# A change to a kernel

A Trainium2 kernel in raw Bass. Each change is traced through the code before it is run; then its result is given, and at the end why.

## The inputs

The reference program's inputs, by name, type and shape:

~~~text
L0_attn_x: float32 [1, 2048, 512]
L0_attn_Win: float32 [64, 512]
L0_attn_bin: float32 [64]
L0_attn_ln1_w: float32 [4, 64]
L0_attn_ln1_b: float32 [4, 64]
L0_attn_phz_re: float32 [4, 64]
L0_attn_phz_im: float32 [4, 64]
L0_attn_lc_re: float32 [4, 64]
L0_attn_lc_im: float32 [4, 64]
L0_attn_sc_lin: float32 [4, 64]
L0_attn_ln2_w: float32 [4, 64]
L0_attn_ln2_b: float32 [4, 64]
L0_attn_W1: float32 [4, 256, 64]
L0_attn_b1: float32 [4, 256]
L0_attn_W2: float32 [4, 64, 256]
L0_attn_b2: float32 [4, 64]
L0_attn_lnl_w: float32 [64]
L0_attn_lnl_b: float32 [64]
L0_attn_Wout: float32 [512, 64]
L0_attn_bout: float32 [512]
L0_ffn_codebook: float32 [8192, 8]
L0_ffn_idx_gate: int32 [1376, 64]
L0_ffn_idx_up: int32 [1376, 64]
L0_ffn_idx_down: int32 [512, 172]
~~~

## The kernel

This version passes the check below. Parts that the changes do not touch are left out, as marked.

~~~python
from contextlib import ExitStack
import numpy as np
import concourse.bass as bass
from concourse import mybir
# ... lines 5 to 10 stand in the diff
EPS = 1e-5
TINY = 1e-30
LN1_W, LN1_B, SC_LIN, LN2_W, LN2_B, B2, PHZ_RE, PHZ_IM, LC_RE, LC_IM, B1 = range(11)
PER_LAYER = 12
COS_C, SIN_C, DECAY, STATE0, B1P = 12, 13, 14, 15, 16
LAYER_COLS = 18
def build(nc, a, out):
    L, D = a["L0_attn_ln1_w"].shape
    T, V = a["L0_attn_x"].shape[1:]
    FF = a["L0_attn_W1"].shape[1]
    CB, CS = a["L0_ffn_codebook"].shape
    INNER = a["L0_ffn_idx_gate"].shape[0]
    C = 512
    NC = T // C
    NT = T // P
    TPC = C // P
    KT = V // P
    FK = FF // P
    FULL = INNER // P
# ... lines 30 to 41 stand in the diff
        def sem(name):
            return ctx.enter_context(nc.semaphore(name))
        bank = [ctx.enter_context(nc.psum_tensor(f"bank{i}", [P, 512], F32)) for i in range(8)]
# ... lines 45 to 71 stand in the diff
            lay = at("lay", [P, LAYER_COLS])
            tab = at("tab", [P, L, C])
            tab_l = at("tab_l", [P, C])
            cosp = at("cosp", [P, L, 10])
            sinp = at("sinp", [P, L, 10])
            small = at("small", [P, 12, L])
            sgn = at("sgn", [P, 1])
# ... lines 79 to 87 left out
            w2_in = at("w2_in", [D, L, FF])
            win_in = at("win_in", [D, V])
            wout_in = at("wout_in", [P, KT, D])
            w1t_all = at("w1t_all", [D, L, FF])
            w2t_all = at("w2t_all", [P, L, FK, D])
            w1t = at("w1t", [D, FF])
            w2t = at("w2t", [P, FK, D])
# ... lines 95 to 136 stand in the diff
                for half in range(2):
                    sp.dma_start(rows[n:NL:PER_LAYER, half * D:(half + 1) * D], a[name]).then_inc(s["rows_in"], 16)
            for k in range(FK):
                sp.dma_start(rows[B1 + k:NL:PER_LAYER, :], a["L0_attn_b1"][:, k * P:(k + 1) * P]).then_inc(s["rows_in"], 16)
# ... lines 141 to 151 stand in the diff
            sp.wait_ge(s["stored"], 16 * NT)
        @block.gpsimd
        def _(pool):
            pool.memset(ident[:, :], 0.0).then_inc(s["consts_made"], 1)
            pool.memset(perm[:, :], 0.0).then_inc(s["consts_made"], 1)
            pool.memset(dup_ident[:, :], 0.0).then_inc(s["consts_made"], 1)
            pool.wait_ge(s["consts_made"], 3)
            pool.affine_select(out=ident[:, :], in_=ident[:, :], compare_op=ALU.not_equal, fill=1.0, base=0,
                               pattern=[[-1, P]], channel_multiplier=1).then_inc(s["masks_made"], 1)
            for base, m in ((-D, perm), (D, perm), (0, dup_ident), (-D, dup_ident)):
                if base == D or (base == -D and m is dup_ident):
# ... lines 163 to 188 stand in the diff
                act.dma_start(x[:, c * TPC:(c + 1) * TPC, :], x_in[:, c * TPC:(c + 1) * TPC, :]).then_inc(s[f"x_in{c}"], 16)
            act.dma_start(win_in[:, :], a["L0_attn_Win"]).then_inc(s["w_in"], 16)
            act.dma_start(w1_in[:, :, :], a["L0_attn_W1"].rearrange("l (k p) d -> p (l k) d", p=P)).then_inc(s["w_in"], 16)
            act.dma_start(w2_in[:, :, :], a["L0_attn_W2"].rearrange("l d f -> d l f")).then_inc(s["w_in"], 16)
            act.dma_start(wout_in[:, :, :], a["L0_attn_Wout"].rearrange("(k p) d -> p k d", p=P)).then_inc(s["w_in"], 16)
            act.dma_start(bout_row[:, :], a["L0_attn_bout"].rearrange("(o v) -> o v", o=1)).then_inc(s["bout_in"], 16)
            def keep_x(t):
                act.wait_ge(s["turned_x"], t + 1)
                c = t // TPC
                if c >= 2:
                    act.wait_ge(s["h_sum"], c - 1)
                act.activation(xt[:, c % 2 * 2:c % 2 * 2 + 2, :, (t % TPC) * P:(t % TPC + 1) * P],
                               bank[4 + t % 4][:, :].rearrange("p (a b n) -> p a b n", a=2, b=2), ACT.Copy).then_inc(s["x_kept"], 1)
# ... lines 202 to 212 left out
            act.wait_ge(s["cols_made"], 1)
            keep_h(0)
            for c in range(2, NC):
                for t in range(c * TPC, (c + 1) * TPC):
# ... lines 217 to 227 stand in the diff
                               w2t_all[:, bass.ds(l, 1), :, :].rearrange("p o k d -> p (o k d)"), ACT.Copy).then_inc(s["w_copied"], 1)
                for c in range(NC):
                    act.wait_ge(s["centred"], l * 2 * NC + c + 1)
                    act.activation(sq[:, c, :], bank[c][:, :], ACT.Square).then_inc(s["squared"], 1)
                for c in range(NC):
                    act.wait_ge(s["averaged"], l * 2 * NC + c + 1)
                    root(rs[:, c, :], bank[4 + c][:, :]).then_inc(s["rooted"], 1)
# ... lines 235 to 245 left out
                for c in range(NC):
                    act.wait_ge(s["spread"], l * NC + c + 1)
                    for k in range(FK):
                        last = act.activation(ff[:, c, k, :], bank[4 * k + c][:, :], ACT.Silu, bias=lay[:, B1P + k:B1P + k + 1])
                    last.then_inc(s["ff_made"], 1)
            for c in range(NC):
                act.wait_ge(s["centred"], L * 2 * NC + c + 1)
                act.activation(sq[0:D, c, :], bank[c][0:D, :], ACT.Square).then_inc(s["squared"], 1)
            for c in range(NC):
                act.wait_ge(s["averaged"], L * 2 * NC + c + 1)
                root(rs[0:D, c, :], bank[4 + c][0:D, :]).then_inc(s["rooted"], 1)
            def keep_x1(t):
                act.wait_ge(s["x1_turned"], t + 1)
                act.activation(x1t_hi[:, :, t * P:(t + 1) * P], bank[4 + t % 4][:, :].rearrange("p (k n) -> p k n", k=KT),
                               ACT.Copy).then_inc(s["x1_hi"], 1)
            for t in range(NT + 2):
                if t < NT:
                    act.wait_ge(s["aggregated"], t + 1)
# ... lines 264 to 288 stand in the diff
        @block.tensor
        def _(pe):
            def mm(dst, lhs, rhs, start=True, stop=True):
                return pe.matmul(dst, lhs, rhs, start=start, stop=stop)
            pe.wait_ge(s["masks_made"], 1)
            pe.wait_ge(s["rows_in"], 16 * ROW_DMAS)
            pe.transpose(bank[0][:, 0:ROWS], rows[:, :], ident[0:ROWS, 0:ROWS]).then_inc(s["turned_w"], 1)
            def turn_x(t):
                if t % TPC == 0:
                    pe.wait_ge(s[f"x_in{t // TPC}"], 16)
                if t >= 4:
                    pe.wait_ge(s["x_kept"], t - 3)
                for k in range(KT):
                    last = pe.transpose(bank[4 + t % 4][:, k * P:(k + 1) * P], x[:, t, k * P:(k + 1) * P], ident[:, :])
                last.then_inc(s["turned_x"], 1)
            def h_in(c):
# ... lines 305 to 308 left out
                for k in range(KT):
                    last = mm(bank[c][0:D, :], wint[:, k, :], xt[:, c % 2 * 2 + k // 2, k % 2, :], k == 0, k == KT - 1)
# ... lines 311 to 314 left out
            for half in range(2):
                for n in range(4):
                    m = half * 4 + n
                    last = pe.transpose(bank[1 + half][0:D, n * P:(n + 1) * P], w1_in[:, m, :], ident[:, :])
                last.then_inc(s["turned_w"], 1)
            for m in range(L * FK):
                last = pe.transpose(bank[3][:, m * D:(m + 1) * D], w2_in[:, m // FK, (m % FK) * P:(m % FK + 1) * P], ident[0:D, 0:D])
            last.then_inc(s["turned_w"], 1)
            pe.wait_ge(s["w_kept"], 2)
            for k in range(KT):
                last = pe.transpose(bank[1][:, k * D:(k + 1) * D], win_in[:, k * P:(k + 1) * P], ident[0:D, 0:D])
            last.then_inc(s["turned_w"], 1)
            for k in range(KT):
                last = pe.transpose(bank[2][0:D, k * P:(k + 1) * P], wout_in[:, k, :], ident[:, :])
# ... lines 329 to 332 left out
            pe.wait_ge(s["w_kept"], 5)
            for m in range(L * FK):
                last = mm(bank[0][:, m:m + 1], w1t_all[:, m // FK, (m % FK) * P:(m % FK + 1) * P], cols[0:D, m // FK, LN2_B:LN2_B + 1])
            last.then_inc(s["b1_sum"], 1)
            mm(bank[3][0:1, :], last_cols[0:D, 1:2], woutt[0:D, :]).then_inc(s["bout_sum"], 1)
            h_in(0)
            for c in range(2, NC):
                for t in range(c * TPC, (c + 1) * TPC):
                    turn_x(t)
# ... lines 342 to 347 stand in the diff
                for c in range(NC):
                    pe.wait_ge(s["h_made"], l * NC + c + 1)
                    mm(bank[c][:, :], centre[:, :], h[:, c * C:(c + 1) * C]).then_inc(s["centred"], 1)
                for c in range(NC):
                    pe.wait_ge(s["squared"], l * 2 * NC + c + 1)
                    mm(bank[4 + c][:, :], mean_p[:, :], sq[:, c, :]).then_inc(s["averaged"], 1)
                pe.wait_ge(s["layer_cols"], l + 1)
                for c in range(NC):
                    if c < NC - 1:
                        pe.wait_ge(s["scanned"], l * NC + c + 1)
                        mm(bank[4 + c][:, 0:1], turn[:, :], g[:, c, C - 1:C]).then_inc(s["rotated"], 1)
# ... lines 359 to 367 left out
                for c in range(NC):
                    pe.wait_ge(s["normed2"], l * NC + c + 1)
                    for k in range(FK):
                        last = mm(bank[4 * k + c][:, :], w1t[:, k * P:(k + 1) * P], g[0:D, c, :])
                    last.then_inc(s["spread"], 1)
                for c in range(NC):
                    pe.wait_ge(s["ff_made"], l * NC + c + 1)
                    for k in range(FK):
                        last = mm(bank[c][0:D, :], w2t[:, k, :], ff[:, c, k, :], k == 0, k == FK - 1)
# ... lines 377 to 383 left out
            def turn_x1(t):
# ... lines 385 to 387 left out
                for k in range(KT):
                    last = pe.transpose(bank[4 + t % 4][:, k * P:(k + 1) * P], x[:, t, k * P:(k + 1) * P], ident[:, :])
                last.then_inc(s["x1_turned"], 1)
            pe.wait_ge(s["last_normed"], NC)
            for t in range(NT + 3):
                if t < NT:
                    if t >= 4:
                        pe.wait_ge(s["x_added"], t - 3)
                    mm(bank[t % 4][:, :], hn[:, t * P:(t + 1) * P], woutt[:, :]).then_inc(s["attn_out"], 1)
                if t >= 3:
                    turn_x1(t - 3)
            def exact3(dst, w, v, start, stop):
# ... lines 400 to 444 stand in the diff
            def link(ins):
                chained[0] += 1
                ins.then_inc(s["link"], 1)
# ... lines 448 to 453 stand in the diff
            v.memset(hn[D:D + 1, :], 1.0)
            v.memset(sgn[0:D, :], 1.0)
            v.memset(sgn[D:P, :], -1.0)
# ... lines 457 to 459 left out
            link(v.memset(tabq[D:P, :, 0:1], 1.0))
            v.wait_ge(s["masks_made"], 5)
            v.tensor_scalar(centre[:, 0:D], ident[0:D, 0:D], -1.0 / D, None, ALU.add)
            v.tensor_scalar(centre[:, D:P], ident[0:D, 0:D], -1.0 / D, None, ALU.add).then_inc(s["means_made"], 1)
# ... lines 464 to 474 left out
            link(v.tensor_scalar(S[4], S[2], TINY, None, ALU.is_lt))
            link(v.reciprocal(S[1], S[0]))
            v.tensor_tensor(S[5], re, S[1], ALU.mult)
            link(v.tensor_tensor(S[6], im, S[1], ALU.mult))
            link(tt(S[0], S[5], S[3], ALU.mult))
            v.tensor_tensor(S[6], S[6], S[3], ALU.mult)
            link(tt(S[5], S[0], S[4], ALU.add))
# ... lines 482 to 487 stand in the diff
            v.tensor_copy(w1t_all[:, 2:4, :].rearrange("d l f -> d (l f)"), bank[2][0:D, :]).then_inc(s["w_kept"], 1)
            v.wait_ge(s["turned_w"], 4)
            v.tensor_copy(w2t_all[:, :, :, :].rearrange("p l k d -> p (l k d)"), bank[3][:, :]).then_inc(s["w_kept"], 1)
            v.wait_ge(s["turned_w"], 5)
            v.tensor_copy(wint[:, :, :].rearrange("p k d -> p (k d)"), bank[1][:, 0:KT * D]).then_inc(s["w_kept"], 1)
            v.wait_ge(s["turned_w"], 6)
            v.tensor_copy(woutt[0:D, :], bank[2][0:D, :]).then_inc(s["w_kept"], 1)
            v.wait_ge(s["phase_sqrt"], 1)
            tt(S[9], S[2], S[8], ALU.mult).then_inc(s["mag_made"], 1)
# ... lines 497 to 527 left out
            tt(cols[:, :, SIN_C], sinp[:, :, 9], sg, ALU.mult)
            tt(S[0], cols[:, :, LC_RE], tab[:, :, 1], ALU.mult)
            link(tt(S[1], cols[:, :, LC_IM], tabq[:, :, 1], ALU.mult))
            link(tt(S[4], S[0], S[1], ALU.subtract))
            tt(cols[:, :, STATE0], S[4], sg, ALU.mult)
# ... lines 533 to 545 stand in the diff
                v.wait_ge(s["lay_kept"], l + 1)
                v.tensor_scalar(turn_a[:, :], perm[:, :], lay[:, SIN_C:SIN_C + 1], None, ALU.mult).then_inc(s["turn_begun"], 1)
                v.tensor_scalar(scale_add[:, :], dup_ident[:, :], lay[:, SC_LIN:SC_LIN + 1], None, ALU.mult)
                v.wait_ge(s["turn_begun"], l + 1)
                v.scalar_tensor_tensor(turn[:, :], ident[:, :], lay[:, COS_C:COS_C + 1], turn_a[:, :], ALU.mult, ALU.add
                                       ).then_inc(s["layer_cols"], 1)
                for c in range(NC):
                    v.wait_ge(s["rooted"], l * 2 * NC + c + 1)
                    tt(xn[:, c, :], bank[c][:, :], rs[:, c, :], ALU.mult).then_inc(s["normed"], 1)
                for c in range(NC):
                    v.wait_ge(s["silu_made"], l * NC + c + 1)
                    tt(xn[:, c, :], sq[:, c, :], tab_l[:, :], ALU.mult).then_inc(s["turned_back"], 1)
# ... lines 558 to 576 left out
                    v.scalar_tensor_tensor(hc, bank[c][0:D, :], lay[0:D, B2:B2 + 1], hc, ALU.add, ALU.add).then_inc(s["h_made"], 1)
# ... lines 578 to 581 left out
            def measure(t, n):
                v.bn_stats(stats[:, t, :], x[:, t, :]).then_inc(s["stats_made"], 1)
                v.wait_ge(s["stats_made"], n + 1)
                v.bn_aggr(mv[:, t, :], stats[:, t, :]).then_inc(s["aggregated"], 1)
            def normalize(t, n, signal):
                v.wait_ge(s["rstd_made"], n + 1)
                v.tensor_scalar(x[:, t, :], x[:, t, :], mv[:, t, 0:1], rstd[:, t:t + 1], ALU.subtract, ALU.mult).then_inc(s[signal], 1)
            def keep_lo(t):
                v.wait_ge(s["x1_hi"], t + 1)
                tt(x1t_lo[:, :, t * P:(t + 1) * P], bank[4 + t % 4][:, :].rearrange("p (k n) -> p k n", k=KT),
                   x1t_hi[:, :, t * P:(t + 1) * P].bitcast(F32), ALU.subtract).then_inc(s["x1_lo"], 1)
            for t in range(NT + 4):
                if t < NT:
                    v.wait_ge(s["attn_out"], t + 1)
                    tt(x[:, t, :], x[:, t, :], bank[t % 4][:, :], ALU.add).then_inc(s["x_added"], 1)
                    v.wait_ge(s["x_added"], t + 1)
                    measure(t, t)
                if 1 <= t <= NT:
# ... lines 600 to 637 stand in the diff
        "L0_ffn_idx_gate", "L0_ffn_idx_up", "L0_ffn_idx_down"]
def kernel(**inputs):
    import concourse.bacc as bacc
# ... lines 641 to 647 left out
    shape = inputs["L0_attn_x"].shape
# ... lines 649 to 652 left out
~~~

## The check

Each version is built for the chip and then run in the instruction-level simulator with its race detector on. The run must end, and the outputs must be finite and agree with the reference within bounds. A version can fail by a data race, a semaphore race, a deadlock, NaN or inf, wrong values, a read of memory that it has not written, or a refusal by the build. The simulator fills memory that was never written with NaN and refuses most reads of bytes that still belong to an earlier tile.

## Change 1, to the kernel above

~~~diff
--- before.py
+++ after.py
@@ -5,6 +5,7 @@
 F32 = mybir.dt.float32
 F32R = mybir.dt.float32r
 I32 = mybir.dt.int32
+U16 = mybir.dt.uint16
 ALU = mybir.AluOpType
 ACT = mybir.ActivationFunctionType
 P = 128
@@ -30,12 +31,22 @@
     REST = INNER - FULL * P
     JG = V // CS
     JD = P // CS
+    JH = JG // 2
+    JP = JG + JH
+    GROUPS = JP // JD
+    QUADS = JP // 4
+    TILES = FULL + 1
+    LOW = 512
+    LT = LOW // P
+    HIGH = CB // LOW
+    AHEAD = 2
     NL = L * PER_LAYER
     LNL_W, LNL_B, BIN, ROWS = NL, NL + 1, NL + 2, NL + 3
     x_in = a["L0_attn_x"][0].rearrange("(t p) v -> p t v", p=P)
     y_out = out[0].rearrange("(t p) v -> p t v", p=P)
     ctx = ExitStack()
     attn_ctx = ExitStack()
+    parts = nc.dram_tensor("index_parts", (TILES, 2, JP, P), U16).ap()
     with ctx:
         def sb(name, shape, dt=F32, where=ctx):
             return where.enter_context(nc.sbuf_tensor(name, shape, dt))
@@ -45,27 +56,34 @@
         x = sb("x", [P, NT, V])
         x1t_hi = sb("x1t_hi", [P, KT, T], F32R)
         ident = sb("ident", [P, P])
-        stage_gate = [sb(f"stage_gate{b}", [P, V]) for b in range(2)]
-        stage_up = [sb(f"stage_up{b}", [P, V]) for b in range(2)]
+        stage_gate = [sb(f"stage_gate{b}", [P, V // 2]) for b in range(2)]
         stage_down = [sb(f"stage_down{b}", [P, KT, P]) for b in range(2)]
-        idx_gate = [sb(f"idx_gate{b}", [P, JG], I32) for b in range(2)]
-        idx_up = [sb(f"idx_up{b}", [P, JG], I32) for b in range(2)]
+        idx_gate = [sb(f"idx_gate{b}", [P, JH], I32) for b in range(2)]
         idx_down = [sb(f"idx_down{b}", [P, KT, JD], I32) for b in range(2)]
         stats = sb("stats", [P, NT, 6])
         mv = sb("mv", [P, NT, 2])
         rstd = sb("rstd", [P, NT])
         eps = sb("eps", [P, 1])
-        hn = sb("hn", [D + 1, T])
-        woutt = sb("woutt", [D + 1, V])
+        book = [sb(f"book{p}", [P, LT, CS * HIGH], F32R) for p in range(2)]
+        adder = sb("adder", [P, 2 * P - CS], F32R)
+        low_of = sb("low_of", [P, LT])
+        high_of = sb("high_of", [P, 1])
         with attn_ctx:
             def at(name, shape, dt=F32):
                 return sb(name, shape, dt, attn_ctx)
-            h = at("h", [D, T])
             sq = at("sq", [P, NC, C])
             rs = at("rs", [P, NC, C])
             xn = at("xn", [P, NC, C])
             g = at("g", [P, NC, C])
+            h = at("h", [D, T])
             ff = at("ff", [P, NC, FK, C])
+            hn = at("hn", [D + 1, T])
+            woutt = at("woutt", [D + 1, V])
+            book_in = at("book_in", [P, HIGH, LT, CS])
+            adder_in = at("adder_in", [P, 2 * P - CS])
+            iota_low = at("iota_low", [P, LT], I32)
+            iota_m = at("iota_m", [P, 1], I32)
+            parts_t = at("parts_t", [JP, TILES, 2, P], U16)
             rows = at("rows", [ROWS, P])
             cols = at("cols", [P, L, LAYER_COLS])
             last_cols = at("last_cols", [P, 3])
@@ -95,42 +113,60 @@
             wint = at("wint", [P, KT, D])
             bout_row = at("bout_row", [1, V])
         xt, tabq, tmp = ff, g, xn
+        high_f, low_f = (b[:, :, :].rearrange("p c n -> p (c n)")[:, 0:TILES * JP] for b in (sq, rs))
+        high_i, low_i = (b[:, :, :].bitcast(I32).rearrange("p c n -> p (c n)")[:, 0:TILES * JP] for b in (sq, rs))
+        picked_idx = high_i.rearrange("p (k j) -> p k j", k=TILES)
         x1t_lo = sb("x1t_lo", [P, KT, T], F32R)
-        wg = [[sb(f"wg{b}{p}", [P, KT, P], F32R) for p in range(2)] for b in range(2)]
-        wu = [[sb(f"wu{b}{p}", [P, KT, P], F32R) for p in range(2)] for b in range(2)]
-        wd = [[sb(f"wd{b}{p}", [P, V], F32R) for p in range(2)] for b in range(2)]
-        silu = sb("silu", [P, 2, C])
+        wg = [sb(f"wg{b}", [P, 2, KT, P], F32R) for b in range(2)]
+        wu = [sb(f"wu{b}", [P, 2, KT, P], F32R) for b in range(2)]
+        wd = [sb(f"wd{b}", [P, 2, V], F32R) for b in range(2)]
         prod = sb("prod", [P, 2, C])
-        act_hi = sb("act_hi", [P, T], F32R)
-        act_lo = sb("act_lo", [P, T], F32R)
-        sem_names = """idx_rows_in0 idx_rows_in1 gate_in0 gate_in1 up_in0 up_in1 down_in0 down_in1
+        act_hi = sb("act_hi", [P, 2, T], F32R)
+        act_lo = sb("act_lo", [P, 2, T], F32R)
+        one_hot = [sb(f"one_hot{b}", [P, LT, 4 * P], F32R) for b in range(2)]
+        chosen = [sb(f"chosen{b}", [P, 2, 4 * P], F32R) for b in range(2)]
+        bc = [sb(f"bc{b}", [P, 2, 8 * P], U16) for b in range(2)]
+        sem_names = """idx_rows_in0 idx_rows_in1 gate_in0 gate_in1 down_in0 down_in1
             x_in0 x_in1 x_in2 x_in3 rows_in w_in bout_in consts_made masks_made turned_w turned_x x_kept h_made bout_made
             cols_made phase_sqrt phase_tanh q_made mag_made link b1_sum b1_made tables_made layer_cols w_copied
             centred squared averaged rooted normed silu_made rotated scanned damped mixed h_mid normed2
             spread ff_made ff_back last_normed attn_out x_added aggregated rstd_made x1_made x1_turned x1_hi x1_lo
             stage_free turned_stage w_hi w_lo gate_made up_made gate_silu product act_hi_made act_lo_made
-            down_made down_added out_normed stored h_sum w_kept eps_made means_made bout_sum
+            down_made down_added out_normed stored h_sum book_in idx_in idx_cleared idx_split parts_turned
+            parts_kept parts_out bc_in0 bc_in1 one_hot_made candidates chosen_made summed picked_kept iotas_made book_made w_kept eps_made means_made bout_sum
             stage_claimed lay_kept turn_begun turned_back stats_made""".split()
         s = {n: sem(n) for n in sem_names}
         ROW_DMAS = 2 * 10 + FK + 2 * 3
         block = ctx.enter_context(nc.Block())
         @block.sync
         def _(sp):
-            def index_rows(b, waited, gate, up, down):
-                if waited is not None:
-                    sp.wait_ge(s[f"gate_in{b}"], waited)
-                    sp.wait_ge(s[f"up_in{b}"], waited)
-                    sp.wait_ge(s[f"down_in{b}"], waited)
-                n, j = gate.shape[0], down.shape[2]
-                sp.dma_start(idx_gate[b][0:n, :], gate).then_inc(s[f"idx_rows_in{b}"], 16)
-                sp.dma_start(idx_up[b][0:n, :], up).then_inc(s[f"idx_rows_in{b}"], 16)
-                sp.dma_start(idx_down[b][:, :, 0:j], down).then_inc(s[f"idx_rows_in{b}"], 16)
             ig, iu = a["L0_ffn_idx_gate"], a["L0_ffn_idx_up"]
             idn = a["L0_ffn_idx_down"].rearrange("(q p) j -> p q j", p=P)
-            def tile_indices(b, k, waited):
-                index_rows(b, waited, ig[bass.ds(k * P, P), :], iu[bass.ds(k * P, P), :], idn[:, :, bass.ds(k * JD, JD)])
-            tile_indices(0, 0, None)
-            tile_indices(1, 1, None)
+            last = FULL * P
+            def index_rows(b, k, waited):
+                if waited is not None:
+                    sp.wait_ge(s[f"gate_in{b}"], waited * (16 * JH))
+                    sp.wait_ge(s[f"down_in{b}"], waited * (16 * KT * JD))
+                sp.dma_start(idx_gate[b][:, :], ig[bass.ds(k * P, P), JH:JG]).then_inc(s[f"idx_rows_in{b}"], 16)
+                sp.dma_start(idx_down[b][:, :, :], idn[:, :, bass.ds(k * JD, JD)]).then_inc(s[f"idx_rows_in{b}"], 16)
+            def last_index_rows(b, waited):
+                sp.wait_ge(s[f"gate_in{b}"], waited * (16 * JH))
+                sp.wait_ge(s[f"down_in{b}"], waited * (16 * KT * JD))
+                sp.dma_start(idx_gate[b][0:REST, :], ig[last:INNER, JH:JG]).then_inc(s[f"idx_rows_in{b}"], 16)
+                sp.dma_start(idx_down[b][:, :, 0:REST // CS], idn[:, :, FULL * JD:]).then_inc(s[f"idx_rows_in{b}"], 16)
+            def spread_parts(k):
+                for e in range(QUADS // 2):
+                    if e >= 2 or not isinstance(k, int):
+                        sp.wait_ge(s["chosen_made"], k * QUADS + 2 * e - 2)
+                    src = parts[bass.ds(k, 1), :, 8 * e:8 * e + 8, :].rearrange("o m j p -> o m (j p)").to_broadcast([P, 2, 8 * P])
+                    sp.dma_start(bc[e % 2][:, :, :], src).then_inc(s[f"bc_in{e % 2}"], 16)
+            sp.dma_start(picked_idx[:, 0:FULL, 0:JG], iu[0:last, :].rearrange("(k p) j -> p k j", p=P)).then_inc(s["idx_in"], 16)
+            sp.dma_start(picked_idx[:, 0:FULL, JG:JP], ig[0:last, 0:JH].rearrange("(k p) j -> p k j", p=P)).then_inc(s["idx_in"], 16)
+            index_rows(0, 0, None)
+            index_rows(1, 1, None)
+            sp.wait_ge(s["idx_cleared"], 1)
+            sp.dma_start(picked_idx[0:REST, FULL, 0:JG], iu[last:INNER, :]).then_inc(s["idx_in"], 16)
+            sp.dma_start(picked_idx[0:REST, FULL, JG:JP], ig[last:INNER, 0:JH]).then_inc(s["idx_in"], 16)
             per_layer = ["L0_attn_ln1_w", "L0_attn_ln1_b", "L0_attn_sc_lin", "L0_attn_ln2_w", "L0_attn_ln2_b", "L0_attn_b2",
                          "L0_attn_phz_re", "L0_attn_phz_im", "L0_attn_lc_re", "L0_attn_lc_im"]
             for n, name in enumerate(per_layer):
@@ -141,11 +177,23 @@
             for n, name in ((LNL_W, "L0_attn_lnl_w"), (LNL_B, "L0_attn_lnl_b"), (BIN, "L0_attn_bin")):
                 for half in range(2):
                     sp.dma_start(rows[n:n + 1, half * D:(half + 1) * D], a[name].rearrange("(o d) -> o d", o=1)).then_inc(s["rows_in"], 16)
-            with sp.Fori(1, FULL // 2) as i:
+            for half in range(2):
+                sp.dma_start(book_in[:, 8 * half:8 * half + 8, :, :],
+                             a["L0_ffn_codebook"][half * CB // 2:(half + 1) * CB // 2, :].rearrange("(h k p) e -> p h k e", k=LT, p=P)
+                             ).then_inc(s["book_in"], 16)
+            for k in range(TILES):
+                sp.wait_ge(s["parts_kept"], k + 1)
+                sp.dma_start(parts[k].rearrange("m j p -> j m p"), parts_t[:, k, :, :]).then_inc(s["parts_out"], 16)
+            sp.wait_ge(s["parts_out"], 16 * TILES)
+            sp.wait_ge(s["x1_lo"], NT)
+            spread_parts(0)
+            with sp.Fori(0, FULL // 2 - 1) as i:
                 for b in range(2):
-                    tile_indices(b, 2 * i + b, i * (16 * JG))
-            last = FULL * P
-            index_rows(0, (FULL // 2) * 16 * JG, ig[last:INNER, :], iu[last:INNER, :], idn[:, :, FULL * JD:])
+                    index_rows(b, 2 * i + 2 + b, i + 1)
+                    spread_parts(2 * i + 1 + b)
+            last_index_rows(0, FULL // 2)
+            for k in (FULL - 1, FULL):
+                spread_parts(k)
             for t in range(NT):
                 sp.wait_ge(s["out_normed"], t + 1)
                 sp.dma_start(y_out[:, t, :], x[:, t, :]).then_inc(s["stored"], 16)
@@ -163,26 +211,35 @@
                     pool.wait_ge(s["masks_made"], 2 if m is perm else 4)
                 pool.affine_select(out=m[:, :], in_=m[:, :], compare_op=ALU.not_equal, fill=1.0, base=base,
                                    pattern=[[-1, m.shape[1]]], channel_multiplier=1).then_inc(s["masks_made"], 1)
-            pool.sem_inc(s["stage_free"], 6)
+            pool.memset(adder_in[:, :], 0.0).then_inc(s["consts_made"], 1)
+            pool.wait_ge(s["consts_made"], 4)
+            block8 = adder_in[:, P - CS:P]
+            pool.memset(block8, 1.0).then_inc(s["consts_made"], 1)
+            pool.iota(iota_low[:, :], pattern=[[P, LT]], base=0, channel_multiplier=1).then_inc(s["iotas_made"], 1)
+            pool.iota(iota_m[:, :], pattern=[[0, 1]], base=0, channel_multiplier=1).then_inc(s["iotas_made"], 1)
+            pool.wait_ge(s["consts_made"], 5)
+            pool.affine_select(out=block8, in_=block8, compare_op=ALU.is_ge, fill=0.0, base=0,
+                               pattern=[[-HIGH, CS]], channel_multiplier=1).then_inc(s["masks_made"], 1)
+            pool.wait_ge(s["masks_made"], 6)
+            pool.affine_select(out=block8, in_=block8, compare_op=ALU.is_ge, fill=0.0, base=HIGH - 1,
+                               pattern=[[HIGH, CS]], channel_multiplier=-1).then_inc(s["masks_made"], 1)
+            pool.sem_inc(s["stage_free"], 4)
             def gather(dst, idx, sm):
                 pool.indirect_dma_start(dst, None, a["L0_ffn_codebook"],
                                         bass.IndirectOffsetOnAxis(ap=idx, axis=0)).then_inc(sm, 16)
             def gathers(b, arrived, freed, n, jd):
                 pool.wait_ge(s[f"idx_rows_in{b}"], arrived)
-                for m, (stage, idx, sm) in enumerate(((stage_gate, idx_gate, "gate_in"), (stage_up, idx_up, "up_in"))):
-                    pool.wait_ge(s["stage_free"], freed + m + 1)
-                    pool.sem_inc(s["stage_claimed"], 1)
-                    for j in range(JG):
-                        gather(stage[b][0:n, j * CS:(j + 1) * CS], idx[b][0:n, j:j + 1], s[f"{sm}{b}"])
-                pool.wait_ge(s["stage_free"], freed + 3)
+                pool.wait_ge(s["stage_free"], freed)
                 pool.sem_inc(s["stage_claimed"], 1)
                 for q in range(KT):
                     for j in range(jd):
                         gather(stage_down[b][:, q, j * CS:(j + 1) * CS], idx_down[b][:, q, j:j + 1], s[f"down_in{b}"])
+                for j in range(JH):
+                    gather(stage_gate[b][0:n, j * CS:(j + 1) * CS], idx_gate[b][0:n, j:j + 1], s[f"gate_in{b}"])
             with pool.Fori(0, FULL // 2) as i:
                 for b in range(2):
-                    gathers(b, i * 48 + 48, i * 6 + 3 * b, P, JD)
-            gathers(0, (FULL // 2) * 48 + 48, 3 * FULL, REST, REST // CS)
+                    gathers(b, i * 32 + 32, i * 4 + 2 * b + 2, P, JD)
+            gathers(0, (FULL // 2) * 32 + 32, 2 * FULL + 2, REST, REST // CS)
         @block.scalar
         def _(act):
             for c in range(NC):
@@ -217,11 +274,15 @@
                     keep_x(t)
                 keep_h(c - 1)
             keep_h(NC - 1)
+            for k in range(TILES):
+                act.wait_ge(s["parts_turned"], k + 1)
+                act.activation(parts_t[:, k, :, :], bank[4 + k % 4][0:JP, 0:2 * P].rearrange("j (m p) -> j m p", m=2),
+                               ACT.Copy).then_inc(s["parts_kept"], 1)
             def root(dst, src):
                 return act.activation(dst, src, ACT.Abs_reciprocal_sqrt, bias=eps[0:dst.shape[0], :])
             act.wait_ge(s["eps_made"], 1)
             with act.Fori(0, L) as l:
-                act.wait_ge(s["ff_back"], l * NC)
+                act.wait_ge(s["h_made"], l * NC + NC)
                 act.wait_ge(s["w_kept"], 5)
                 act.activation(w1t[:, :], w1t_all[:, bass.ds(l, 1), :].rearrange("d o f -> d (o f)"), ACT.Copy).then_inc(s["w_copied"], 1)
                 act.activation(w2t[:, :, :].rearrange("p k d -> p (k d)"),
@@ -264,25 +325,42 @@
                     root(rstd[:, t:t + 1], mv[:, t, 1:2]).then_inc(s["rstd_made"], 1)
                 if t >= 2:
                     keep_x1(t - 2)
-            def ffn(b, k, n):
-                for m, w in enumerate((wg, wu)):
-                    act.wait_ge(s["turned_stage"], 3 * k + m + 1)
-                    act.activation(w[b][0][:, :, 0:n], bank[2 + m][:, :].rearrange("p (k n) -> p k n", k=KT)[:, :, 0:n],
-                                   ACT.Copy).then_inc(s["w_hi"], 1)
-                act.wait_ge(s["turned_stage"], 3 * k + 3)
-                act.activation(wd[b][0][0:n, :], bank[4][0:n, :], ACT.Copy).then_inc(s["w_hi"], 1)
-                for c in range(NC + 1):
-                    if c < NC:
-                        act.wait_ge(s["gate_made"], NC * k + c + 1)
-                        act.wait_ge(s["product"], NC * k + max(c - 1, 0))
-                        act.activation(silu[0:n, c % 2, :], bank[0][0:n, :], ACT.Silu).then_inc(s["gate_silu"], 1)
-                    if c:
-                        act.wait_ge(s["product"], NC * k + c)
-                        act.activation(act_hi[0:n, (c - 1) * C:c * C], prod[0:n, (c - 1) % 2, :], ACT.Copy).then_inc(s["act_hi_made"], 1)
+            def keep_picked(b, k, g):
+                act.wait_ge(s["summed"], k * QUADS + 4 * g + 4)
+                w, q = (wu[b], g) if g < KT else (wg[b], g - KT)
+                act.activation(w[:, :, q, :], bank[3][:, 0:2 * P].rearrange("p (m n) -> p m n", m=2), ACT.Copy).then_inc(s["picked_kept"], 1)
+            def turned_hi(b, k, n):
+                act.wait_ge(s["turned_stage"], 2 * k + 1)
+                act.activation(wd[b][0:n, 0, :], bank[2][0:n, :], ACT.Copy).then_inc(s["w_hi"], 1)
+                act.wait_ge(s["turned_stage"], 2 * k + 2)
+                act.activation(wg[b][:, 0, 2:KT, 0:n], bank[0][:, 0:2 * P].rearrange("p (k n) -> p k n", k=2)[:, :, 0:n],
+                               ACT.Copy).then_inc(s["w_hi"], 1)
+            def silu(b, k, n, c):
+                act.wait_ge(s["gate_made"], NC * k + c + 1)
+                act.wait_ge(s["act_lo_made"], NC * k + c - 1 + AHEAD)
+                act.activation(prod[0:n, c % 2, :], bank[0][0:n, :], ACT.Silu).then_inc(s["gate_silu"], 1)
+            def product_hi(b, k, n, c):
+                act.wait_ge(s["product"], NC * k + c + 1)
+                act.activation(act_hi[0:n, b, c * C:(c + 1) * C], prod[0:n, c % 2, :], ACT.Copy).then_inc(s["act_hi_made"], 1)
+            for g in range(GROUPS):
+                keep_picked(0, 0, g)
             with act.Fori(0, FULL // 2) as i:
                 for b in range(2):
-                    ffn(b, 2 * i + b, P)
-            ffn(0, FULL, REST)
+                    k = 2 * i + b
+                    turned_hi(b, k, P)
+                    for slot in range(QUADS):
+                        step, c = (3, slot // 6) if b == 0 else (1, slot // 2)
+                        if c < NC and slot % (2 * step) == step:
+                            silu(b, k, P, c)
+                        if c < NC and slot % (2 * step) == 2 * step - 1:
+                            product_hi(b, k, P, c)
+                        if slot % 4 == 0 and slot:
+                            keep_picked(1 - b, k + 1, slot // 4 - 1)
+                    keep_picked(1 - b, k + 1, GROUPS - 1)
+            turned_hi(0, FULL, REST)
+            for c in range(NC):
+                silu(0, FULL, REST, c)
+                product_hi(0, FULL, REST, c)
             for t in range(NT):
                 act.wait_ge(s["aggregated"], NT + t + 1)
                 root(rstd[:, t:t + 1], mv[:, t, 1:2]).then_inc(s["rstd_made"], 1)
@@ -342,6 +420,16 @@
                 h_in(c - 1)
             pe.wait_ge(s["bout_made"], 1)
             h_in(NC - 1)
+            pe.wait_ge(s["idx_split"], 1)
+            for k in range(TILES):
+                if k < 4:
+                    pe.wait_ge(s["x_kept"], NT)
+                else:
+                    pe.wait_ge(s["parts_kept"], k - 3)
+                for m, part in enumerate((low_f, high_f)):
+                    last = pe.transpose(bank[4 + k % 4][0:JP, m * P:(m + 1) * P], part[:, k * JP:(k + 1) * JP], ident[:, :])
+                last.then_inc(s["parts_turned"], 1)
+            pe.wait_ge(s["parts_kept"], TILES)
             pe.wait_ge(s["means_made"], 3)
             pe.wait_ge(s["h_made"], NC)
             with pe.Fori(0, L) as l:
@@ -400,45 +488,88 @@
                 mm(dst, w[0], v[0], start, False)
                 mm(dst, w[0], v[1], False, False)
                 return mm(dst, w[1], v[0], False, stop)
-            def ffn(b, i, k, n):
-                jd = n // CS
-                pe.wait_ge(s[f"gate_in{b}"], i * (16 * JG) + 16 * JG)
+            def candidates(k, slot):
+                pe.wait_ge(s["one_hot_made"], k * QUADS + slot + 1)
+                if slot >= 2 or not isinstance(k, int):
+                    pe.wait_ge(s["chosen_made"], k * QUADS + slot - 1)
+                for m in range(2):
+                    for q in range(LT):
+                        last = mm(bank[4 + 2 * (slot % 2) + m][:, :], book[m][:, q, :], one_hot[slot % 2][:, q, :], q == 0, q == LT - 1)
+                last.then_inc(s["candidates"], 1)
+            def add_up(k, slot):
+                pe.wait_ge(s["chosen_made"], k * QUADS + slot + 1)
+                if slot % 4 == 0 and (slot or not isinstance(k, int)):
+                    pe.wait_ge(s["picked_kept"], k * GROUPS + slot // 4)
+                for jj in range(4):
+                    j = slot % 4 * 4 + jj
+                    last = mm(bank[3][:, 0:2 * P].rearrange("p (m n) -> p m n", m=2), adder[:, P - CS - CS * j:2 * P - CS - CS * j],
+                              chosen[slot % 2][:, :, jj * P:(jj + 1) * P], j == 0, j == JD - 1)
+                last.then_inc(s["summed"], 1)
+            def turn_stage(b, i, k, n):
+                pe.wait_ge(s[f"down_in{b}"], i * (16 * KT * JD) + 16 * KT * (n // CS))
                 for q in range(KT):
-                    last = pe.transpose(bank[2][:, q * P:q * P + n], stage_gate[b][0:n, q * P:(q + 1) * P], ident[0:n, 0:n])
+                    last = pe.transpose(bank[2][0:n, q * P:(q + 1) * P], stage_down[b][:, q, 0:n], ident[:, :])
                 last.then_inc(s["turned_stage"], 1)
-                pe.wait_ge(s[f"up_in{b}"], i * (16 * JG) + 16 * JG)
+                pe.wait_ge(s[f"gate_in{b}"], i * (16 * JH) + 16 * JH)
+                for q in range(2):
+                    last = pe.transpose(bank[0][:, q * P:q * P + n], stage_gate[b][0:n, q * P:(q + 1) * P], ident[0:n, 0:n])
+                last.then_inc(s["turned_stage"], 1)
+            def hidden(b, k, n, c, w, dst, made, read):
+                if c:
+                    pe.wait_ge(s[read], NC * k + c)
+                tok = slice(c * C, (c + 1) * C)
                 for q in range(KT):
-                    last = pe.transpose(bank[3][:, q * P:q * P + n], stage_up[b][0:n, q * P:(q + 1) * P], ident[0:n, 0:n])
-                last.then_inc(s["turned_stage"], 1)
-                pe.wait_ge(s[f"down_in{b}"], i * (16 * KT * JD) + 16 * KT * jd)
-                for q in range(KT):
-                    last = pe.transpose(bank[4][0:n, q * P:(q + 1) * P], stage_down[b][:, q, 0:n], ident[:, :])
-                last.then_inc(s["turned_stage"], 1)
-                pe.wait_ge(s["w_hi"], 3 * k + 3)
-                pe.wait_ge(s["w_lo"], 3 * k + 3)
-                pe.sem_inc(s["stage_free"], 3)
-                for c in range(NC):
-                    tok = slice(c * C, (c + 1) * C)
-                    for w, dst, read, made in ((wg, 0, "gate_silu", "gate_made"), (wu, 1, "product", "up_made")):
-                        pe.wait_ge(s[read], NC * k + c)
-                        for q in range(KT):
-                            last = exact3(bank[dst][0:n, :], (w[b][0][:, q, 0:n], w[b][1][:, q, 0:n]),
-                                          (x1t_hi[:, q, tok], x1t_lo[:, q, tok]), q == 0, q == KT - 1)
-                        last.then_inc(s[made], 1)
-                for t in range(NT):
-                    if t % TPC == 0:
-                        pe.wait_ge(s["act_hi_made"], NC * k + t // TPC + 1)
-                        pe.wait_ge(s["act_lo_made"], NC * k + t // TPC + 1)
-                    pe.wait_ge(s["down_added"], NT * k + max(t - 2, 0))
-                    tok = slice(t * P, (t + 1) * P)
-                    exact3(bank[5 + t % 3][:, :], (act_hi[0:n, tok], act_lo[0:n, tok]), (wd[b][0][0:n, :], wd[b][1][0:n, :]),
-                           True, True).then_inc(s["down_made"], 1)
+                    last = exact3(bank[dst][0:n, :], (w[b][:, 0, q, 0:n], w[b][:, 1, q, 0:n]),
+                                  (x1t_hi[:, q, tok], x1t_lo[:, q, tok]), q == 0, q == KT - 1)
+                last.then_inc(s[made], 1)
+            def up(b, k, n, c):
+                if c == 0:
+                    pe.wait_ge(s["picked_kept"], k * GROUPS + GROUPS)
+                hidden(b, k, n, c, wu, 1, "up_made", "product")
+            def gate(b, k, n, c):
+                if c == 0:
+                    pe.wait_ge(s["w_hi"], 2 * k + 2)
+                    pe.wait_ge(s["w_lo"], 2 * k + 2)
+                    pe.sem_inc(s["stage_free"], 2)
+                hidden(b, k, n, c, wg, 0, "gate_made", "gate_silu")
+            def down(i, k, n, tiles, t, banks):
+                if t % TPC == 0:
+                    pe.wait_ge(s["act_hi_made"], NC * k + t // TPC + 1)
+                    pe.wait_ge(s["act_lo_made"], NC * k + t // TPC + 1 + AHEAD)
+                if t >= len(banks):
+                    pe.wait_ge(s["down_added"], NT * i + t + 1 - len(banks))
+                tok = slice(t * P, (t + 1) * P)
+                for b in range(tiles):
+                    last = exact3(bank[banks[t % len(banks)]][:, :], (act_hi[0:n, b, tok], act_lo[0:n, b, tok]),
+                                  (wd[b][0:n, 0, :], wd[b][0:n, 1, :]), b == 0, b == tiles - 1)
+                last.then_inc(s["down_made"], 1)
             pe.wait_ge(s["x1_hi"], NT)
             pe.wait_ge(s["x1_lo"], NT)
+            for slot in range(QUADS):
+                candidates(0, slot)
+                if slot:
+                    add_up(0, slot - 1)
+            add_up(0, QUADS - 1)
             with pe.Fori(0, FULL // 2) as i:
                 for b in range(2):
-                    ffn(b, i, 2 * i + b, P)
-            ffn(0, FULL // 2, FULL, REST)
+                    k = 2 * i + b
+                    turn_stage(b, i, k, P)
+                    for slot in range(QUADS):
+                        candidates(k + 1, slot)
+                        if slot:
+                            add_up(k + 1, slot - 1)
+                        step = 3 if b == 0 else 1
+                        if slot % step == 0 and slot // step < 2 * NC:
+                            (gate if slot // step % 2 else up)(b, k, P, slot // step // 2)
+                        if b and slot >= 2 * NC:
+                            down(i, k, P, 2, slot - 2 * NC, (2,))
+                    add_up(k + 1, QUADS - 1)
+            turn_stage(0, FULL // 2, FULL, REST)
+            for c in range(NC):
+                up(0, FULL, REST, c)
+                gate(0, FULL, REST, c)
+            for t in range(NT):
+                down(FULL // 2, FULL, REST, 1, t, (2, 4, 5, 6))
         @block.vector
         def _(v):
             chained = [0]
@@ -448,6 +579,8 @@
                 v.wait_ge(s["link"], chained[0])
             def tt(o, x0, x1, op):
                 return v.tensor_tensor(o, x0, x1, op)
+            v.sem_inc(s["act_lo_made"], AHEAD)
+            v.memset(picked_idx[REST:P, FULL, :], 0).then_inc(s["idx_cleared"], 1)
             v.memset(eps[:, :], EPS).then_inc(s["eps_made"], 1)
             v.memset(mean_p[:, :], 1.0 / P).then_inc(s["means_made"], 1)
             v.memset(mean_d[:, :], 1.0 / D).then_inc(s["means_made"], 1)
@@ -482,6 +615,11 @@
             v.tensor_tensor(S[0], S[5], S[5], ALU.mult)
             link(tt(S[1], S[6], S[6], ALU.mult))
             tt(S[7], S[0], S[1], ALU.add).then_inc(s["q_made"], 1)
+            v.wait_ge(s["idx_in"], 64)
+            link(v.tensor_scalar(low_i, high_i, LOW - 1, None, ALU.bitwise_and))
+            v.tensor_copy(low_f, low_i)
+            link(v.tensor_scalar(high_i, high_i, LOW.bit_length() - 1, None, ALU.logical_shift_right))
+            v.tensor_copy(high_f, high_i).then_inc(s["idx_split"], 1)
             v.wait_ge(s["turned_w"], 2)
             v.tensor_copy(w1t_all[:, 0:2, :].rearrange("d l f -> d (l f)"), bank[1][0:D, :]).then_inc(s["w_kept"], 1)
             v.wait_ge(s["turned_w"], 3)
@@ -533,13 +671,23 @@
             v.wait_ge(s["b1_sum"], 1)
             v.tensor_tensor(cols[:, :, B1P:B1P + FK], cols[:, :, B1:B1 + FK], bank[0][:, 0:L * FK].rearrange("p (l k) -> p l k", l=L),
                             ALU.add).then_inc(s["b1_made"], 1)
+            v.wait_ge(s["iotas_made"], 2)
+            v.wait_ge(s["masks_made"], 7)
+            v.wait_ge(s["book_in"], 32)
+            v.tensor_copy(low_of[:, :], iota_low[:, :])
+            link(v.tensor_scalar(iota_m[:, :], iota_m[:, :], HIGH - 1, None, ALU.bitwise_and))
+            v.tensor_copy(high_of[:, :], iota_m[:, :])
+            v.tensor_copy(adder[:, :], adder_in[:, :])
+            for q in range(LT):
+                link(v.tensor_copy(book[0][:, q, :].rearrange("p (e h) -> p h e", e=CS), book_in[:, :, q, :]))
+                tt(book[1][:, q, :].rearrange("p (e h) -> p h e", e=CS), book_in[:, :, q, :],
+                   book[0][:, q, :].rearrange("p (e h) -> p h e", e=CS).bitcast(F32), ALU.subtract).then_inc(s["book_made"], 1)
             v.wait_ge(s["bout_sum"], 1)
             v.wait_ge(s["bout_in"], 16)
             tt(woutt[D:D + 1, :], bank[3][0:1, :], bout_row[:, :], ALU.add).then_inc(s["bout_made"], 1)
             v.wait_ge(s["b1_made"], 1)
             v.wait_ge(s["phase_tanh"], 1)
             with v.Fori(0, L) as l:
-                v.wait_ge(s["ff_back"], l * NC)
                 v.wait_ge(s["h_made"], l * NC + NC)
                 v.tensor_copy(tab_l[:, :], tab[:, bass.ds(l, 1), :].rearrange("p o c -> p (o c)"))
                 v.tensor_copy(lay[:, :], cols[:, bass.ds(l, 1), :].rearrange("p o c -> p (o c)")).then_inc(s["lay_kept"], 1)
@@ -600,38 +748,75 @@
                     normalize(t - 1, t - 1, "x1_made")
                 if t >= 4:
                     keep_lo(t - 4)
-            def ffn(b, k, n, final):
-                for m, w in enumerate((wg, wu)):
-                    v.wait_ge(s["w_hi"], 3 * k + m + 1)
-                    tt(w[b][1][:, :, 0:n], bank[2 + m][:, :].rearrange("p (k n) -> p k n", k=KT)[:, :, 0:n],
-                       w[b][0][:, :, 0:n].bitcast(F32), ALU.subtract).then_inc(s["w_lo"], 1)
-                v.wait_ge(s["w_hi"], 3 * k + 3)
-                tt(wd[b][1][0:n, :], bank[4][0:n, :], wd[b][0][0:n, :].bitcast(F32), ALU.subtract).then_inc(s["w_lo"], 1)
-                for c in range(NC + 1):
-                    if c < NC:
-                        v.wait_ge(s["gate_silu"], NC * k + c + 1)
-                        v.wait_ge(s["up_made"], NC * k + c + 1)
-                        v.wait_ge(s["act_hi_made"], NC * k + max(c - 1, 0))
-                        v.wait_ge(s["act_lo_made"], NC * k + max(c - 1, 0))
-                        tt(prod[0:n, c % 2, :], silu[0:n, c % 2, :], bank[1][0:n, :], ALU.mult).then_inc(s["product"], 1)
-                    if c:
-                        v.wait_ge(s["act_hi_made"], NC * k + c)
-                        tok = slice((c - 1) * C, c * C)
-                        tt(act_lo[0:n, tok], prod[0:n, (c - 1) % 2, :], act_hi[0:n, tok].bitcast(F32), ALU.subtract
-                           ).then_inc(s["act_lo_made"], 1)
-                for t in range(NT + final):
-                    if t < NT:
-                        v.wait_ge(s["down_made"], NT * k + t + 1)
-                        tt(x[:, t, :], x[:, t, :], bank[5 + t % 3][:, :], ALU.add).then_inc(s["down_added"], 1)
-                        if final:
-                            v.wait_ge(s["down_added"], NT * k + t + 1)
-                            measure(t, NT + t)
-                    if final and t:
-                        normalize(t - 1, NT + t - 1, "out_normed")
+            def one_hots(k, slot):
+                half, at0 = slot // 2, slot % 2 * 4 * P
+                if slot % 2 == 0:
+                    v.wait_ge(s[f"bc_in{half % 2}"], k * (16 * QUADS // 4) + 16 * (half // 2) + 16)
+                if slot >= 2 or not isinstance(k, int):
+                    v.wait_ge(s["candidates"], k * QUADS + slot - 1)
+                for q in range(LT):
+                    last = v.tensor_scalar(one_hot[slot % 2][:, q, :], bc[half % 2][:, 0, at0:at0 + 4 * P], low_of[:, q:q + 1], None,
+                                           ALU.is_equal)
+                last.then_inc(s["one_hot_made"], 1)
+            def choose(k, slot):
+                half, at0 = slot // 2, slot % 2 * 4 * P
+                v.wait_ge(s["candidates"], k * QUADS + slot + 1)
+                if slot >= 2 or not isinstance(k, int):
+                    v.wait_ge(s["summed"], k * QUADS + slot - 1)
+                for m in range(2):
+                    last = v.scalar_tensor_tensor(chosen[slot % 2][:, m, :], bc[half % 2][:, 1, at0:at0 + 4 * P], high_of[:, 0:1],
+                                                  bank[4 + 2 * (slot % 2) + m][:, :], ALU.is_equal, ALU.mult)
+                last.then_inc(s["chosen_made"], 1)
+            def turned_lo(b, k, n):
+                v.wait_ge(s["w_hi"], 2 * k + 1)
+                tt(wd[b][0:n, 1, :], bank[2][0:n, :], wd[b][0:n, 0, :].bitcast(F32), ALU.subtract).then_inc(s["w_lo"], 1)
+                v.wait_ge(s["w_hi"], 2 * k + 2)
+                tt(wg[b][:, 1, 2:KT, 0:n], bank[0][:, 0:2 * P].rearrange("p (k n) -> p k n", k=2)[:, :, 0:n],
+                   wg[b][:, 0, 2:KT, 0:n].bitcast(F32), ALU.subtract).then_inc(s["w_lo"], 1)
+            def product(b, k, n, c):
+                v.wait_ge(s["up_made"], NC * k + c + 1)
+                v.wait_ge(s["gate_silu"], NC * k + c + 1)
+                pc = prod[0:n, c % 2, :]
+                tt(pc, pc, bank[1][0:n, :], ALU.mult).then_inc(s["product"], 1)
+            def product_lo(b, k, n, c):
+                v.wait_ge(s["act_hi_made"], NC * k + c + 1)
+                tok = slice(c * C, (c + 1) * C)
+                tt(act_lo[0:n, b, tok], prod[0:n, c % 2, :], act_hi[0:n, b, tok].bitcast(F32), ALU.subtract).then_inc(s["act_lo_made"], 1)
+            def add_down(i, t, banks):
+                v.wait_ge(s["down_made"], NT * i + t + 1)
+                tt(x[:, t, :], x[:, t, :], bank[banks[t % len(banks)]][:, :], ALU.add).then_inc(s["down_added"], 1)
+            def quad(k, slot):
+                if slot == 0:
+                    one_hots(k, 0)
+                if slot < QUADS - 1:
+                    one_hots(k, slot + 1)
+                choose(k, slot)
+            for slot in range(QUADS):
+                quad(0, slot)
             with v.Fori(0, FULL // 2) as i:
                 for b in range(2):
-                    ffn(b, 2 * i + b, P, False)
-            ffn(0, FULL, REST, True)
+                    k = 2 * i + b
+                    turned_lo(b, k, P)
+                    for slot in range(QUADS):
+                        quad(k + 1, slot)
+                        step, c = (3, slot // 6) if b == 0 else (1, slot // 2)
+                        if c < NC and slot % (2 * step) == step:
+                            product(b, k, P, c)
+                        if c < NC and slot % (2 * step) == 2 * step - 1:
+                            product_lo(b, k, P, c)
+                        if b and slot >= 2 * NC:
+                            add_down(i, slot - 2 * NC, (2,))
+            turned_lo(0, FULL, REST)
+            for c in range(NC):
+                product(0, FULL, REST, c)
+                product_lo(0, FULL, REST, c)
+            for t in range(NT + 1):
+                if t < NT:
+                    add_down(FULL // 2, t, (2, 4, 5, 6))
+                    v.wait_ge(s["down_added"], NT * (FULL // 2) + t + 1)
+                    measure(t, NT + t)
+                if t:
+                    normalize(t - 1, NT + t - 1, "out_normed")
 _INS = ["L0_attn_x", "L0_attn_Win", "L0_attn_bin", "L0_attn_ln1_w", "L0_attn_ln1_b", "L0_attn_phz_re", "L0_attn_phz_im",
         "L0_attn_lc_re", "L0_attn_lc_im", "L0_attn_sc_lin", "L0_attn_ln2_w", "L0_attn_ln2_b", "L0_attn_W1", "L0_attn_b1",
         "L0_attn_W2", "L0_attn_b2", "L0_attn_lnl_w", "L0_attn_lnl_b", "L0_attn_Wout", "L0_attn_bout", "L0_ffn_codebook",
~~~

### Trace

1. Hunks in order.
 - Sizes: `JH`, `JP`, `GROUPS`, `QUADS`, `TILES`, `LOW`, `HIGH`, and a DRAM tensor `parts`.
 - SBUF: halved `stage_gate`, no up stage, new `book`, `adder`, `one_hot`, `chosen`, `bc`, `parts_t`; `hn`, `woutt` move into `attn_ctx`; `act_hi/lo` are doubled.
 - Sync: index loads, `parts` stores, `spread_parts` into `bc`.
 - Pool: iotas, `adder_in` masks, fewer gathers, `stage_free` in steps of 2 per tile.
 - ACT: `parts_t` copies, `h_made` for `ff_back`, `keep_picked`, `turned_hi`, `silu`, `product_hi`.
 - PE: part transposes (banks 4-7), `candidates` (4-7), `add_up` (3), `turn_stage` (2 and 0), `up`/`gate` (1/0), `down` (2, at the end 2,4,5,6).
 - Vector: index split, book split, `one_hots`, `choose`, `turned_lo`, `product`, `product_lo`, `add_down`.

2. Numbers. `w1t_all[:, 2:4` gives L=4; the four `x_in` semaphores give NC=4, T=2048, NT=16. KT=4, V=512. `8 * half` twice gives HIGH=16, CB=8192; CS*HIGH should fill 128 columns, so CS=8, JG=64, JH=32, JD=16, JP=96, GROUPS=6, QUADS=24. INNER is 1376, from `L0_ffn_idx_gate`.

3. Does space hold? Before `attn_ctx`: x and x1t_hi 65536, ident 512, stage 6144, idx 768, stats/mv/rstd/eps 580, book 4096, adder 992, small 20: 78648 bytes. After it: x1t_lo 32768, wg/wu/wd 24576, prod 4096, act 32768, one_hot 16384, chosen 8192, bc 8192: 126976. The sum is 205624 against about 212992; the SBUF page of the Trainium skill gives roughly 208 KiB usable. It fits. The `attn_ctx` total cannot be formed from the printed lines.

4. Reused bytes: x1t_lo takes exactly the 32768 bytes of sq, rs, xn, g, whose last use precedes `last_normed`. `bc` is filled after `sp.wait_ge(s["x1_lo"], NT)`, and `one_hots(0, 0)` waits on that `bc_in0`. `hn` and `woutt` bytes fall under prod and act, written only after tile 0 matmuls. No conflict here.

5. Index parts. `picked_idx` in sq is filled by four DMAs (64) plus the memset of rows REST:P, with `idx_cleared` ordering the last pair. `low_i` is made before `high_i` shifts, with `link` between. PE writes banks 4-7 after `x_kept` NT, later `parts_kept` k-3. PE then waits `parts_kept` TILES before the layers reuse sq and rs. Whether partition REST is a legal start for the memset depends on INNER.

6. Adder arithmetic: block8 at columns 120-127 holds 1 where m//16 equals e; the slice from 120-8j places it at output rows 8j..8j+7. Sixteen j values fill one 128-row chunk; groups 0-3 go to `wu`, 4-5 to `wg` chunks 0,1; the gathered JH columns fill chunks 2,3. `high_of` is m & 15, matching the `(e h)` column order. Values agree.

7. `bc` reuse. `spread_parts` e waits `chosen_made` at 24k+2e-2, so slots 2e-4 and 2e-3, the previous users of that buffer, are over. At symbolic k and e=0, the wait is 24k-2, which covers e=10 of the previous tile. `bc_in` per buffer rises 96 per tile; at half 11 the wait is 96k+96. Consistent.

8. Deadlock? Slot s on vector makes one_hots(s+1) before choose(s), so PE finds `one_hot_made` for s+1 ahead. At b=1, slot 3: PE does candidates 3, add_up 2, gate(1); ACT silu(1) then product_hi(1); vector product(1), product_lo(1); up(2) in slot 4 waits product 2 of the tile. `down` t in slot 8+t waits `down_added` 16i+t, given in slot 7+t. SP trip i waits gathers of tile 2i, which need `stage_free` 4i+2, reached through tile 2i-2. No cycle appears.

9. `prod`: silu c waits `act_lo_made` 4k+c-1+2; with the 2 added at the start, product_lo c-2 is over. `up` c=0 and `turn_stage` skip the previous tile's bank 1 and bank 0 readers: does anything cover them? At b=0, product(3) runs in vector slot 21, having waited `gate_silu`; chosen 23 comes later on the vector FIFO and `add_up(k+1, 23)` waits for it. PE is thus behind both readers.

10. The same question for bank 2. In b=1, PE slot 23 issues `candidates(k+1, 23)`, `add_up(k+1, 22)`, then `down` t=15 into bank 2, which itself waits only `down_added` 16i+15, meaning add_down 14. After the loop comes `add_up(k+1, 23)`, waiting `chosen_made` 24(k+1)+24. The next trip begins with `turn_stage(0, i+1, ...)`, transposing into `bank[2][0:n, ...]`.

11. Vector in slot 23 runs `quad(k+1, slot)`, whose choose(23) gives that `chosen_made`, and only afterwards `add_down(i, slot - 2 * NC, (2,))` for t=15, reading bank 2. The chain of step 9 therefore stops one instruction short: add_down 15 stands after the increment PE waits for.

12. Do the other waits of `turn_stage` cover it? It waits `down_in0` and `gate_in0` for tile 2i+2. Those gathers wait `idx_rows_in0` and `stage_free` 4i+6, which PE itself reached in the gate of tile 2i. The SP load of those indices in trip i precedes `spread_parts(2i+1)`. None passes through `down_added` 16i+16. In the next trip `down` t=0 skips its wait, and the later `down_added` waits come long after the transposes.

13. With i=0: PE finishes down 15 (`down_made` 16), four 256-column matmuls of add_up, then writes bank 2; vector starts reading bank 2 at `down_made` 16. The PSUM page says a TensorE write and a VectorE access in one bank and quadrant at once is a collision, and engines are ordered only by semaphores. The same gap precedes `turn_stage(0, FULL // 2, FULL, REST)`.

14. Within the trip, tile 2i+1's turn_stage uses bank 2 with no down pending, and down t=0 lies after `w_lo` in `gate` c=0. Last-tile banks 4,5,6 have choose readers finished before the last add_up. Stage, wd and wg reuse follow PE order.

15. Weighed: the bank 2 overwrite is unordered at every loop trip's end, whatever the timing, and no earlier certain fault was found. The memset's start at partition REST leaves a small build risk. The forecast is a data race between `turn_stage` and add_down t=15.

Verdict before the run: it fails with a data race (chance of passing: 13 in 100).

### Result

The version failed with a data race.

~~~text
PsumBankConflict: PSUM bank conflict (core 0): PE WRITE(bank2) and the earlier DVE READ(bank2) both use PSUM bank 2, partitions 0-31, and nothing orders them: the earlier instruction is DVE instruction #894 and engine PE is only synchronized with DVE instructions through #893.
Prior Instruction I-5698 : DVE TensorTensor wait:S[down_made]>=R[DVE_tmp_5695] out=[dt.float32@x_set+7680:[[8192, 128], [1, 512]]] in=[dt.float32@x_set+7680:[[8192, 128], [1, 512]], dt.float32@bank2_set:[[512, 128], [1, 512]]] op=AluOpType.add  update:S[down_added]++1
Current Instruction I-2633 :  PE Matmult wait:S[down_in0]>=R[PE_tmp_2630] out=[dt.float32@bank2_set:[[512, 128], [1, 128]]] in=[dt.float32@ident_set:[[128, 128], [1, 128]], dt.float32@stage_down0_set:[[512, 128], [1, 128]]] start_tensor_calc=True stop_tensor_calc=True is_transpose=True tile_size=(128, 128) tile_position=(0, 0) 
~~~

## Trying a fix

Steps 10 to 13 found this. Offset 7680 is 15*512, so DVE #894 is `add_down` for t=15, and #893 is the last instruction of `choose` in slot 23. PE's I-2633 is `turn_stage` into `bank[2]`; it needs a `down_added` wait, also before the last tile.

~~~diff
--- before.py
+++ after.py
@@ -507,4 +507,6 @@
                 last.then_inc(s["summed"], 1)
             def turn_stage(b, i, k, n):
+                if b == 0:
+                    pe.wait_ge(s["down_added"], NT * i)
                 pe.wait_ge(s[f"down_in{b}"], i * (16 * KT * JD) + 16 * KT * (n // CS))
                 for q in range(KT):
~~~

Each trip makes NT `down_added` increments, so `NT * i` covers the last `add_down` of the trip before, and `NT * (FULL // 2)` covers the last tile. At i=0 the count is 0. PE has issued the `down` and `candidates` that the vector needs, so no cycle forms. The next increment needs a later `down_made`, so none races with the wait. What remains is a fault in the last tile or in values, which the early stop may have hidden. Chance of passing: 82 in 100.

The patched version failed with a data race.

~~~text
RaceCondition: Single-core race (core 0)
WRITE(bc0) without proper synchronization with prior op READ(bc0) which is DVE instruction #1846, but this WRITE is only synchronized with DVE instructions through #1841. The current op is SDMA packets on HWDGE queue of SP (qSPDynamicHW) engines 0,1,2,3,4,5,6,7,8,9,10,11,12,13,14,15 (#175 on engine 0).
Prior Instruction I-5649 : DVE TensorScalarPtr out=[dt.float32r@one_hot1_set+1536:[[2048, 128], [1, 512]]] in=[dt.uint16@bc0_set+512:[[2048, 128], [1, 512]], dt.float32@low_of_set+3:[[4, 128], [1, 1]]] op0=AluOpType.is_equal reverse0=False op1=AluOpType.bypass reverse1=False apply_transpose=False is_tensor_scalar_addr=False is_scalar_tensor_tensor=False is_tensor_tensor_scan=False negate_second_output=False  update:S[one_hot_made]++1
[cut]
~~~

### A second try, on top of the first

The bank 2 fault is gone; an independent fault that it hid now shows. The message, cut at its end, sets an SP write of `bc0` against DVE #1846, the `one_hots` read at offset 512 into `one_hot1`: an odd slot. `spread_parts` skips its `chosen_made` wait for e of 0 and 1 when k is an int. After the loop `FULL - 1` and `FULL` are ints, though only tile 0 has no earlier reader. SP's last wait, e=11 of tile `FULL - 2`, covers `choose` through slot 19, #1841. One `add_down`, #1842, and the four `one_hots` of slot 21, #1843 to #1846, follow and read half 10 in `bc0`. The change's `isinstance` test is at fault; every nonzero k must wait. In `one_hots`, `choose`, `candidates` and `add_up` the only int k is 0.

~~~diff
--- before.py
+++ after.py
@@ -157,5 +157,5 @@
             def spread_parts(k):
                 for e in range(QUADS // 2):
-                    if e >= 2 or not isinstance(k, int):
+                    if e >= 2 or not isinstance(k, int) or k:
                         sp.wait_ge(s["chosen_made"], k * QUADS + 2 * e - 2)
                     src = parts[bass.ds(k, 1), :, 8 * e:8 * e + 8, :].rearrange("o m j p -> o m (j p)").to_broadcast([P, 2, 8 * P])
~~~

For the two tail tiles e=0 now waits 24k-2, past slot 21 of the tile before, and e=1 waits 24k, past slot 23. Those are the last readers of each buffer. The vector reaches both counts from halves already sent, so no deadlock forms. A symbolic k stops at the `isinstance` term and tile 0 is unchanged. The remaining risk is a fault in the last tile, the output or the values, which neither run has yet shown. Chance of passing: 85 in 100.

The patched version passed the check.

The passing run shows both faults gone; it was not run on a chip. Both patches cure: each adds the wait that was missing. They give up the overlap of the last `add_down` with the next transposes, and the early first two sends of the last two tiles. The message shows only a `bc0` write; no run singled out e=1 or tile `FULL`. "SP's last wait" should read its last `chosen_made` wait: `last_index_rows` waits later.

## Why change 1 failed

The PSUM page of the Trainium skill gives the first rule: two engines in one bank and quadrant together collide, with wrong reads, so a chip run that overlaps them is harmed (not run). The kernel before the change kept the two apart: its adds read `bank[5 + t % 3]`, its stage transposes used banks 2 to 4.

For the second, a DMA that refills a buffer must wait until its last reader on a compute engine is done, across tiles too.

The trace in hindsight. The forecast was right. Steps 10 to 12 decided it: the chain through choose 23 ends one instruction before add_down 15.

Step 7 is false: "Consistent". It tested e=0 only for symbolic k, but `for k in (FULL - 1, FULL):` passes Python ints, and the second run failed on that skipped wait.

Step 5 left the start at partition REST open; the patched version keeps the line `v.memset(picked_idx[REST:P, FULL, :], 0)` and passed, so the start at REST was accepted.

To carry over. When a change makes one PSUM bank serve both a loop's last output and the next trip's first write, check that the writer's last wait comes after the final reader and not after an instruction just before it. Where a wait is skipped by `isinstance(k, int)`, try every Python-int call, not only k=0.
